# A change to a kernel

A Trainium2 kernel in raw Bass. Each change is traced through the code before it is run; then its result is given, and at the end why.

## The inputs

From the reference program:

~~~python
kernel_name = 'mk_gnn_resnorm_d1_gnn_r8_8547be'
_drawn_inputs = setup_inputs
def setup_inputs(seed: int=0):
    np.random.seed(seed)
    _w = jnp.asarray
    def _rec_inputs():
        import jax
        import jax.numpy as jnp
        _gk = jax.random.key(seed)
        x = -0.0001006 + 1 * jax.random.normal(jax.random.fold_in(_gk, 1), (12500, 96), jnp.float32)
        _s = jax.random.randint(jax.random.fold_in(_gk, 2), (200000,), 0, 12500, jnp.int32)
        _d = jax.random.randint(jax.random.fold_in(_gk, 3), (200000,), 0, 12500, jnp.int32)
        _loop = jnp.arange(12500, dtype=jnp.int32)
        src = jnp.concatenate([_s, _d, _loop])
        dst = jnp.concatenate([_d, _s, _loop])
        _o = jnp.argsort(dst, stable=True)
        src = src[_o]
        dst = dst[_o]
        edge_attr_96 = 5.93493e-05 + 1.00006 * jax.random.normal(jax.random.fold_in(_gk, 11), (412500, 96), jnp.float32)
        return (x, src, dst, edge_attr_96)
    x, src, dst, edge_attr_96 = _rec_inputs()
    def _L0_gnn_setup():
        import jax, jax.numpy as jnp
        import numpy as np
        N_NODES = 6250
        N_EDGES = 100000
        IN_DIM = 96
        NUM_HEADS = 8
        HEAD_DIM = IN_DIM // NUM_HEADS
        key = jax.random.key(seed)
        ks = jax.random.split(key, 11)
        s = 1.0 / np.sqrt(IN_DIM)
        return {'x': jax.random.normal(ks[0], (N_NODES, IN_DIM), dtype=jnp.float32), 'edge_index': jax.random.randint(ks[1], (2, N_EDGES), 0, N_NODES, dtype=jnp.int64), 'edge_attr': jax.random.normal(ks[2], (N_EDGES, IN_DIM), dtype=jnp.float32), 'Wq': jax.random.normal(ks[3], (IN_DIM, IN_DIM), dtype=jnp.float32) * s, 'bq': jax.random.normal(ks[4], (IN_DIM,), dtype=jnp.float32) * s, 'Wk': jax.random.normal(ks[5], (IN_DIM, IN_DIM), dtype=jnp.float32) * s, 'bk': jax.random.normal(ks[6], (IN_DIM,), dtype=jnp.float32) * s, 'We': jax.random.normal(ks[7], (IN_DIM, IN_DIM), dtype=jnp.float32) * s, 'be': jax.random.normal(ks[8], (IN_DIM,), dtype=jnp.float32) * s, 'Wv': jax.random.normal(ks[9], (IN_DIM, IN_DIM), dtype=jnp.float32) * s, 'bv': jax.random.normal(ks[10], (IN_DIM,), dtype=jnp.float32) * s}
    _L0_gnn_all = _L0_gnn_setup()
    _L0_gnn_in = {k: v for k, v in _L0_gnn_all.items() if k in ('Wq', 'bq', 'Wk', 'bk', 'We', 'be', 'Wv', 'bv')}
    del _L0_gnn_all
    return {'x': x, 'src': src, 'dst': dst, 'edge_attr_96': edge_attr_96, 'L0_gnn_Wq': _L0_gnn_in['Wq'], 'L0_gnn_bq': _L0_gnn_in['bq'], 'L0_gnn_Wk': _L0_gnn_in['Wk'], 'L0_gnn_bk': _L0_gnn_in['bk'], 'L0_gnn_We': _L0_gnn_in['We'], 'L0_gnn_be': _L0_gnn_in['be'], 'L0_gnn_Wv': _L0_gnn_in['Wv'], 'L0_gnn_bv': _L0_gnn_in['bv']}
def setup_inputs(seed=0):
    import zlib
    import numpy as np
    out = dict(_drawn_inputs(seed))
    spreads = {}
    factors = {}
    for name, (base, spread) in spreads.items():
        noise = np.random.default_rng([zlib.crc32(name.encode()), seed]).standard_normal(out[name].shape)
        drawn = base * np.exp(spread * noise) if base else spread * noise
        out[name] = jnp.asarray(drawn.astype(out[name].dtype))
    for name, factor in factors.items():
        out[name] = (out[name] * factor).astype(out[name].dtype)
    return out
~~~

## The kernel

This version passes the check below. Parts that the changes do not touch are left out, as marked.

~~~python
from contextlib import ExitStack
import concourse.bass as bass
from concourse import mybir
ALU = mybir.AluOpType
ACT = mybir.ActivationFunctionType
AX_X = mybir.AxisListType.X
F32 = mybir.dt.float32
BF16 = mybir.dt.bfloat16
I32 = mybir.dt.int32
I16 = mybir.dt.int16
P = 128
HEADS = 8
G = 4
CHUNK = P * G
WIN = 32
WIN_SHIFT = 5
PARTS = 3
SEL = WIN * PARTS
RING = 8
# ... lines 20 to 27 stand in the diff
        engine.wait_ge(sem, value)
def run_steps(engine, step, chunks, lag, round_values=None):
    rounds = (chunks - 1) // RING
    extra_args = () if round_values is None else (None, True)
    for s in range(RING):
        step(s, s, *extra_args)
    with engine.Fori(1, rounds) as i:
# ... lines 35 to 37 left out
        else:
            most, values = round_values(i)
            with engine.If(most > 0):
                for u in range(RING):
                    step(i * RING + u, u, values[u], True)
            with engine.Else():
                for u in range(RING):
# ... lines 45 to 50 stand in the diff
    HD = D // HEADS
    DA = D + 1
    DZ = D + HEADS
    C = (E + CHUNK - 1) // CHUNK
    FULL = E // CHUNK
    DUP = C * CHUNK - E
    NQ = 115
    NJ = FULL // NQ
    ROUNDS = (C - 1) // RING
    TILES = N // NP
    N_PAD = (N + WIN + P - 1) // P * P
# ... lines 62 to 70 stand in the diff
    base_dram = nc.dram_tensor("chunk_base", (C,), I32)
    extra_dram = nc.dram_tensor("chunk_extra_windows", (C,), I32)
    with ExitStack() as ctx:
        def sb(name, shape, dt=F32):
            return ctx.enter_context(nc.sbuf_tensor(name, shape, dt))
        def sem(name):
            return ctx.enter_context(nc.semaphore(name))
        iota_i = sb("iota_i", [P, P], I32)
        part_i = sb("part_i", [P, 1], I32)
        iota = sb("iota", [P, P])
        part = sb("part", [P, 1])
        sel_row_i = sb("sel_row_i", [P, 1], I32)
        sel_row = sb("sel_row", [P, 1])
        ident = sb("ident", [P, P])
# ... lines 85 to 91 stand in the diff
        q_out = sb("q_out", [P, 2, BATCH, PARTS, D], BF16)
        pad_rows = sb("pad_rows", [N_PAD - N, PARTS * D], BF16)
        accT = sb("accT", [P, N_PAD])
        dst_nat = accT[0:NQ, 0:NJ * CHUNK]
        dst16 = sb("dst16", [NQ, NJ * CHUNK], I16)
        dst16_end = sb("dst16_end", [1, CHUNK], I16)
        dst_end_row = sb("dst_end_row", [1, CHUNK], I32)
        dst_end = sb("dst_end", [P, G], I32)
        lohi = sb("lohi", [P, 4, NJ])
        lohi_i = sb("lohi_i", [P, 4, NJ], I32)
# ... lines 102 to 120 left out
        raw_score = sb("raw_score", [P, G * HEADS])
        score = sb("score", [P, 2, G * HEADS])
        msg = sb("msg", [P, 2, G, DZ])
        x_q_win = sb("x_q_win", [SEL, D], BF16)
        x_node_id = sb("x_node_id", [SEL, 1])
# ... lines 126 to 137 stand in the diff
        ident_step = sem("ident_step")
        ident_ready = sem("ident_ready")
        ones_ready = sem("ones_ready")
        weights_in = sem("weights_in")
        dst_in = sem("dst_in")
        ends_in = sem("ends_in")
        pad_zeroed = sem("pad_zeroed")
        x_in_landed = [sem(f"x_in_landed{i}") for i in range(2)]
        x_turned = sem("x_turned")
        x_copied = sem("x_copied")
        kvq_done = sem("kvq_done")
        kv_evac = sem("kv_evac")
# ... lines 150 to 159 stand in the diff
        node_id_ready = sem("node_id_ready")
        dst_turned = sem("dst_turned")
        rel_made = sem("rel_made")
        most_step = sem("most_step")
        most_ready = sem("most_ready")
        acc_zeroed = sem("acc_zeroed")
# ... lines 166 to 195 left out
        accP_copied = sem("accP_copied")
        acc_turned = sem("acc_turned")
        x_res_in = [sem(f"x_res_in{i}") for i in range(2)]
        z_step = sem("z_step")
        y_step = sem("y_step")
        y_attended = sem("y_attended")
        y_centred = sem("y_centred")
# ... lines 203 to 206 left out
        y_ready = sem("y_ready")
        y_stored = [sem(f"y_stored{i}") for i in range(2)]
        kv_t = kv_dram.rearrange("(p t) d -> p t d", t=TILES)
        q_t = q_dram[0:N * PARTS, :].rearrange("(p t k) d -> p t k d", t=TILES, k=PARTS)
        x_t = x.rearrange("(p t) d -> p t d", t=TILES)
        out_t = out.rearrange("(p t) d -> p t d", t=TILES)
        NODE_PARTS = [(0, NP16), (NP16, NP)]
# ... lines 214 to 218 left out
        def landed(engine, sems, c, u, per_load):
            if isinstance(c, int):
                engine.wait_ge(sems[u], per_load * (c // RING + 1))
            else:
                engine.wait_ge(sems[u], (c - u) * (per_load // RING) + per_load)
# ... lines 224 to 228 left out
        def load_most(engine, i):
            return nc.values_load_multi_w_load_instructions(
                rounds_most[0:1, bass.ds(i, 1)], engines=(engine.engine,), min_val=0, max_val=N // WIN,
                skip_runtime_bounds_check_because=IN_TAB)[1][0]
        def within(node):
            return nc.s_assert_within(node, 0, N - 1, skip_runtime_bounds_check_because=
                                      "a chunk's windows end with the one that holds its greatest destination")
# ... lines 236 to 272 stand in the diff
            sp.dma_start(base_dram[FULL:C].rearrange("(a r) -> a r", a=1), lohi_end_i[:, 0:1]).then_inc(range_stored, 16)
            sp.dma_start(extra_dram[FULL:C].rearrange("(a r) -> a r", a=1), lohi_end_i[:, 3:4]).then_inc(range_stored, 16)
# ... lines 275 to 277 left out
            sp.dma_start(base_all[:, :], base_dram.rearrange("(a c) -> a c", a=1).to_broadcast((P, C))).then_inc(tabs_in, 16)
            sp.wait_ge(dst16_made, 2)
            sp.dma_start(dst16_dram[0:FULL * CHUNK].rearrange("(q r) -> q r", q=NQ), dst16[:, :]).then_inc(dst16_stored, 16)
            sp.dma_start(dst16_dram[FULL * CHUNK:C * CHUNK].rearrange("(a r) -> a r", a=1), dst16_end[:, :]).then_inc(dst16_stored, 16)
# ... lines 282 to 289 stand in the diff
                sp.dma_start(dst_b[:, h * HALF:h * HALF + count, :], dst16_dram[bass.ds(s * CHUNK, count * CHUNK)].rearrange(
                    "(a c r) -> a c r", a=1, c=count).to_broadcast((SEL, count, CHUNK))).then_inc(dst_b_in[h], 16)
                sp.dma_start(src_idx[:, h * HALF:h * HALF + whole, :], src[bass.ds(s * CHUNK, whole * CHUNK)].rearrange(
                    "(c p g) -> p c g", p=P, g=G)).then_inc(src_idx_in[h], 16)
                if whole < count:
                    sp.dma_start(src_idx[:, h * HALF + whole, :], src[E - CHUNK:E].rearrange(
                        "(p g) -> p g", g=G)).then_inc(src_idx_in[h], 16)
            def step(s, u, base, further):
                if not isinstance(s, int) or s < C:
                    first_edge = (E - CHUNK if s == C - 1 else s * CHUNK) if isinstance(s, int) else s * CHUNK
                    if base is None:
                        base = sp.value_load(base_tab[0:1, bass.ds(s, 1)], min_val=0, max_val=N - 1)
                    used = s - (HALF if u % HALF == 0 else RING - 1)
                    at_least(sp, ea_turned, used)
                    at_least(sp, kq_done, used)
                    sp.dma_start(ea[:, u, :, :], edge_attr[bass.ds(first_edge, CHUNK), :].rearrange(
                        "(p g) d -> p g d", g=G)).then_inc(ea_in[u], 16)
                    if u % HALF == 0:
                        load_indices(s, u // HALF)
                    sp.dma_start(q_win[:, u, :], q_dram[bass.ds(base * PARTS, SEL), :]).then_inc(q_win_in[u], 16)
                if not further:
                    return
                c = s - 3
                if isinstance(s, int) and not 0 <= c < C:
                    return
                extra = sp.value_load(extra_tab[0:1, bass.ds(c, 1)], min_val=0, max_val=N // WIN)
                with sp.If(extra > 0):
                    base = sp.value_load(base_tab[0:1, bass.ds(c, 1)], min_val=0, max_val=N - 1)
                    with sp.Fori(0, extra) as j:
                        sp.wait_ge(x_load_go, 1)
                        sp.sem_clear(x_load_go)
# ... lines 321 to 346 stand in the diff
            nc.gpsimd.iota(part_i[:, :], pattern=[[0, 1]], base=0, channel_multiplier=1).then_inc(iota_made, 1)
            pool.wait_ge(iota_made, 2)
            nc.gpsimd.iota(sel_row_i[:, :], pattern=[[0, 1]], base=0,
                           channel_multiplier=(512 + PARTS - 1) // PARTS).then_inc(iota_made, 1)
            pool.wait_ge(iota_made, 3)
            nc.gpsimd.memset(xT[D:DA, :, :], 1.0).then_inc(ones_ready, 1)
            pool.wait_ge(ones_ready, 1)
            nc.gpsimd.memset(eaT[D:DA, :, :], 1.0).then_inc(ones_ready, 1)
# ... lines 355 to 366 stand in the diff
                if u % HALF == 0:
                    h = u // HALF
                    loads = 2 if isinstance(s, int) and s + HALF >= C else 1
                    pool.wait_ge(src_idx_in[h], 16 * loads)
                    pool.sem_clear(src_idx_in[h])
                for g in range(G):
                    pool.indirect_dma_start(kv[:, u, g, :], None, kv_dram[:, :],
                                            bass.IndirectOffsetOnAxis(ap=src_idx[:, u, g:g + 1], axis=0)
                                            ).then_inc(kv_in[u], 16)
            run_steps(pool, step, C, 0)
# ... lines 377 to 415 stand in the diff
                    landed(pe, ea_in, s, u, 16)
                    at_least(pe, eaT_copied, s - 1)
                    for g in range(G):
                        last = nc.tensor.transpose(eaT_ps[u % 2][0:D, g * P:(g + 1) * P], ea[:, u, g, :], ident[:, :])
                    last.then_inc(ea_turned, 1)
                c, v = s - 1, (u - 1) % RING
                if not isinstance(s, int) or 0 <= c < C:
                    pe.wait_ge(eaT_copied, c + 1)
                    at_least(pe, kqe_done, c - 1)
                    for g in range(G):
                        last = nc.tensor.matmul(e_ps[v % 2][:, g * D:(g + 1) * D], eaT[:, v % 2, g * P:(g + 1) * P],
                                                w_e[:, :], start=True, stop=True)
                    last.then_inc(e_ready, 1)
# ... lines 429 to 431 left out
                    for g in range(G):
                        last = nc.tensor.matmul(q_ps[v % 2][:, g * D:(g + 1) * D], sel[:, g, :], q_win[:, v, :],
                                                start=(g == 0), stop=(g == G - 1), skip_group_check=True)
                    last.then_inc(q_ready, 1)
                    if further:
                        extra = pe.value_load(extra_tab[0:1, bass.ds(c, 1)], min_val=0, max_val=N // WIN)
                        with pe.If(extra > 0):
                            x_sel = x_ohT[:, :].rearrange("n (p g) -> n g p", g=G)
                            with pe.Fori(0, extra) as j:
# ... lines 441 to 444 left out
                                for g in range(G):
                                    last = nc.tensor.matmul(q_ps[v % 2][:, g * D:(g + 1) * D], x_sel[:, g, :], x_q_win[:, :],
# ... lines 447 to 449 left out
                if not isinstance(s, int) or 0 <= c < C:
                    if further:
                        extra = pe.value_load(extra_tab[0:1, bass.ds(c, 1)], min_val=0, max_val=N // WIN)
                        with pe.If(extra > 0):
                            with pe.Fori(0, extra) as j:
# ... lines 455 to 458 left out
                                for g in range(G):
                                    last = nc.tensor.matmul(sum_ps[v % 2][0:DZ, 0:WIN], msg[:, v % 2, g, :], x_oh[:, g, :],
                                                            start=(g == 0), stop=(g == G - 1))
                                last.then_inc(x_sums_ready, 1)
# ... lines 463 to 466 left out
                    at_least(pe, acc_added, c - 1)
                    for g in range(G):
                        last = nc.tensor.matmul(sum_ps[v % 2][0:DZ, 0:WIN], msg[:, v % 2, g, :], oh[:, v % 2, g, :],
# ... lines 470 to 513 stand in the diff
                    act.wait_ge(ea_turned, s + 1)
                    at_least(act, e_ready, s - 1)
                    nc.scalar.copy(eaT[0:D, u % 2, :], eaT_ps[u % 2][0:D, :]).then_inc(eaT_copied, 1)
                    if u % HALF == 0:
                        landed_half(act, s, u)
                    at_least(act, ohT_built, s)
                    nc.scalar.activation(away[:, :], dst_b[:, u, :], ACT.Abs,
                                         bias=minus_id[:, bass.ds(s, 1)]).then_inc(away_done, 1)
                    act.wait_ge(away_done, s + 1)
                    at_least(act, q_ready, s - 1)
                    nc.scalar.activation(ohT[:, u % 2, :], away[:, :], ACT.Relu, bias=1.0, scale=-1.0).then_inc(ohT_built, 1)
                c, v = s - 2, (u - 2) % RING
                if not isinstance(s, int) or 0 <= c < C:
                    act.wait_ge(score_ready, c + 1)
                    at_least(act, acc_added, c - 1)
# ... lines 529 to 540 stand in the diff
                    act.wait_ge(y_stored[h], (b - h) * 16)
                nc.scalar.activation(ysq[0:NP, h, :, :], y[0:NP, h, :, :], ACT.Square).then_inc(squared, 1)
                act.wait_ge(var_ready, b + 1)
                nc.scalar.activation(stat[0:NP, h, 3, :], stat[0:NP, h, 2, :], ACT.Sqrt).then_inc(rooted, 1)
            collect(0, 0)
# ... lines 546 to 556 stand in the diff
            nc.vector.tensor_copy(iota[:, :], iota_i[:, :]).then_inc(ident_step, 1)
            nc.vector.tensor_copy(part[:, :], part_i[:, :]).then_inc(ident_step, 1)
            nc.vector.tensor_scalar(sel_row_i[:, :], sel_row_i[:, :], 9, None, ALU.logical_shift_right).then_inc(ident_step, 1)
# ... lines 560 to 617 stand in the diff
            dve.wait_ge(most_step, 1)
# ... lines 619 to 621 left out
            dve.wait_ge(rel_made, NJ + 1)
            nc.vector.tensor_scalar(minus_id[:, :], base_all[0:SEL, :], sel_row[0:SEL, 0:1], -1.0,
                                    ALU.add, ALU.mult).then_inc(node_id_ready, 1)
            rel_cg = rel[:, :].rearrange("p (c g) -> p c g", g=G)
            nc.vector.tensor_tensor(rel_cg, rel_cg, base_all[:, :].unsqueeze(2).to_broadcast((P, C, G)),
                                    ALU.subtract).then_inc(node_id_ready, 1)
# ... lines 628 to 634 stand in the diff
                    nc.vector.tensor_scalar(x_node_id[:, :], minus_id[:, bass.ds(c, 1)], -1.0, None, ALU.mult).then_inc(x_id_set, 1)
                    dve.wait_ge(x_id_set, 1)
                    dve.sem_clear(x_id_set)
                    with dve.Fori(0, extra) as j:
                        dve.sem_inc(x_load_go, 1)
                        nc.vector.tensor_scalar(x_node_id[:, :], x_node_id[:, :], float(WIN), None, ALU.add).then_inc(x_id_set, 1)
# ... lines 641 to 646 left out
            def further_sums(c, v, base):
                extra = dve.value_load(extra_tab[0:1, bass.ds(c, 1)], min_val=0, max_val=N // WIN)
                with dve.If(extra > 0):
                    nc.vector.tensor_copy(x_rel[:, :], rel[:, bass.ds(c * G, G)]).then_inc(x_rel_set, 1)
# ... lines 651 to 665 left out
            def step(s, u, base, further):
# ... lines 667 to 670 left out
                sums = not isinstance(s, int) or 0 <= n < C
# ... lines 672 to 689 left out
                if messages:
                    dve.wait_ge(exp_done, m + 1)
                    nc.vector.tensor_tensor(msg[:, um % 2, :, 0:D].rearrange("p g (h d) -> p g h d", d=HD),
                                            kv[:, um, :, D:2 * D].rearrange("p g (h d) -> p g h d", d=HD),
                                            msg[:, um % 2, :, D:DZ].unsqueeze(3).to_broadcast((P, G, HEADS, HD)),
                                            ALU.mult).then_inc(msg_ready, 1)
# ... lines 696 to 700 left out
                if sums:
# ... lines 702 to 706 left out
                    at_least(dve, acc_added, n)
                    acc = accT[0:DZ, bass.ds(base, WIN)]
                    nc.vector.tensor_tensor(acc, sum_ps[un % 2][0:DZ, 0:WIN], acc, ALU.add).then_inc(acc_added, 1)
                if scores:
                    dve.wait_ge(heads_summed, a + 1)
# ... lines 712 to 721 stand in the diff
                dve.wait_ge(z_step, 2 * b + 1)
                nc.vector.reciprocal(zi, zi).then_inc(z_step, 1)
# ... lines 724 to 730 stand in the diff
                else:
                    dve.wait_ge(x_res_in[h], (b - h) * 16 + 32)
                nc.vector.tensor_tensor(yb, yb, x_res[0:NP, h, :, :], ALU.add).then_inc(y_step, 1)
                dve.wait_ge(y_step, 4 * b + 1)
                nc.vector.tensor_reduce(mean, yb, AX_X, ALU.add).then_inc(y_step, 1)
# ... lines 736 to 742 stand in the diff
                nc.vector.tensor_scalar(stat[0:NP, h, 2, :], var, 1.0 / D, EPS_LN, ALU.mult, ALU.add).then_inc(var_ready, 1)
                dve.wait_ge(rooted, b + 1)
# ... lines 745 to 755 stand in the diff
    import numpy as _np
# ... lines 757 to 769 left out
~~~

## The check

Each version is built for the chip and then run in the instruction-level simulator with its race detector on. The run must end, and the outputs must be finite and agree with the reference within bounds. A version can fail by a data race, a semaphore race, a deadlock, NaN or inf, wrong values, a read of memory that it has not written, or a refusal by the build. The simulator fills memory that was never written with NaN and refuses most reads of bytes that still belong to an earlier tile. The race detector takes semaphore waits and drains, with what follows from them, as order. Queue order serves between TensorE's matmuls and transposes, except in the row-tile case below; on another engine it does not order a compute instruction's write after an earlier compute instruction's read, whatever the distance. It also counts as data races, when nothing orders them, two engines on one PSUM bank and 32-partition quadrant, reads included; two matmuls from different row tiles of one tiling mode into one bank and quadrant; and two Pool instructions in which different Q7 cores both read or both write the same 16 partitions, the cores being counted from each operand's start partition. A wait on an engine's compute instruction covers its earlier compute instructions. Most reads of SBUF or PSUM bytes last written under another tensor's name are refused, padding included.

## Change 1, to the kernel above

~~~diff
--- before.py
+++ after.py
@@ -20,8 +20,7 @@
 HALF = RING // 2
 NP = 125
 NP16 = 112
-BATCH = 5
-OUT_TILES = 4
+BATCH = 4
 NOWHERE = -1.0e6
 def at_least(engine, sem, value):
     if not (isinstance(value, int) and value <= 0):
@@ -45,6 +44,15 @@
                     step(i * RING + u, u, values[u], False)
     for s in range(rounds * RING, chunks + lag):
         step(s, s % RING, *extra_args)
+def run_batches(engine, step, batches, lag):
+    pairs = (batches - 5) // 2
+    for b in range(3):
+        step(b, b % 2)
+    with engine.Fori(1, 1 + pairs) as i:
+        for u in range(2):
+            step(i * 2 + 1 + u, (1 + u) % 2)
+    for b in range(3 + 2 * pairs, batches + lag):
+        step(b, b % 2)
 def gnn_kernel(nc, x, src, dst, edge_attr, Wq, bq, Wk, bk, We, be, Wv, bv, out):
     N, D = x.shape
     E = src.shape[0]
@@ -62,9 +70,10 @@
     QSCALE = float(HD) ** -0.5
     EPS_LN = 1e-5
     assert NQ * NJ == FULL and FULL == C - 1 and NP * TILES == N and DUP % G == 0
-    assert TILES % (4 * BATCH) == 0 and TILES % OUT_TILES == 0 and 1 << WIN_SHIFT == WIN
+    BATCHES = TILES // BATCH
+    assert TILES % BATCH == 0 and BATCHES % 2 == 1 and 1 << WIN_SHIFT == WIN
     assert N_PAD < 1 << 15 and SEL <= P
-    assert CHUNK <= 512 and OUT_TILES * DZ <= 512 and NQ * G <= 512
+    assert CHUNK <= 512 and BATCH * max(DZ, NP) <= 512 and NQ * G <= 512
     kv_dram = nc.dram_tensor("kv_table", (N, 2 * D), F32)
     q_dram = nc.dram_tensor("q_table", (N_PAD * PARTS, D), BF16)
     dst16_dram = nc.dram_tensor("dst_by_chunk", (C * CHUNK,), I16)
@@ -85,7 +94,7 @@
         w_kvq = sb("w_kvq", [DA, 3 * D])
         w_e = sb("w_e", [DA, D])
         x_in = sb("x_in", [P, 2, BATCH, D])
-        xT = sb("xT", [DA, 2, P])
+        xT = sb("xT", [DA, 2, BATCH * NP])
         kv_out = sb("kv_out", [P, 2, BATCH, 2 * D])
         q_f = sb("q_f", [P, 2, BATCH, D])
         q_rest = sb("q_rest", [P, BATCH, D])
@@ -126,12 +135,12 @@
         x_ohT = sb("x_ohT", [SEL, CHUNK], BF16)
         x_rel = sb("x_rel", [P, G])
         x_oh = sb("x_oh", [P, G, WIN])
-        accP = sb("accP", [DZ, 2, OUT_TILES, NP])
-        x_res = sb("x_res", [P, 2, OUT_TILES, D])
-        y = sb("y", [P, 2, OUT_TILES, D])
-        ysq = sb("ysq", [P, 2, OUT_TILES, D])
-        z_inv = sb("z_inv", [P, 2, OUT_TILES, HEADS])
-        stat = sb("stat", [P, 2, 4, OUT_TILES])
+        accP = sb("accP", [DZ, 2, BATCH, NP])
+        x_res = sb("x_res", [P, 2, BATCH, D])
+        y = sb("y", [P, 2, BATCH, D])
+        ysq = sb("ysq", [P, 2, BATCH, D])
+        z_inv = sb("z_inv", [P, 2, BATCH, HEADS])
+        stat = sb("stat", [P, 2, 4, BATCH])
         bank = [ctx.enter_context(nc.psum_tensor(f"bank{i}", [P, 512], F32)) for i in range(8)]
         eaT_ps, e_ps, q_ps, sum_ps = bank[0:2], bank[2:4], bank[4:6], bank[6:8]
         iota_made = sem("iota_made")
@@ -150,10 +159,12 @@
         q_evac = sem("q_evac")
         q_split = sem("q_split")
         q_parts_ready = sem("q_parts_ready")
+        pad_stored = sem("pad_stored")
         tables_stored = [sem(f"tables_stored{i}") for i in range(2)]
         range_step = sem("range_step")
         range_ready = sem("range_ready")
         range_stored = sem("range_stored")
+        dst_float = sem("dst_float")
         dst16_made = sem("dst16_made")
         dst16_stored = sem("dst16_stored")
         tabs_in = sem("tabs_in")
@@ -236,37 +247,28 @@
         block = ctx.enter_context(nc.Block())
         @block.sync
         def _(sp):
+            def load_x(b, h):
+                for lo, hi in NODE_PARTS:
+                    sp.dma_start(x_in[lo:hi, h, :, :], x_t[lo:hi, bass.ds(b * BATCH, BATCH), :]).then_inc(x_in_landed[h], 16)
+            load_x(0, 0)
+            load_x(1, 1)
             sp.dma_start(dst_nat.bitcast(I32), dst[0:FULL * CHUNK].rearrange("(q r) -> q r", q=NQ)).then_inc(dst_in, 16)
             sp.dma_start(dst_end_row[:, :], dst[E - CHUNK:E].rearrange("(a r) -> a r", a=1)).then_inc(ends_in, 16)
             sp.dma_start(dst_end[:, :], dst[E - CHUNK:E].rearrange("(p g) -> p g", g=G)).then_inc(ends_in, 16)
-            for k, (w, b) in enumerate(((Wk, bk), (Wv, bv), (Wq, bq))):
-                sp.dma_start(w_kvq[0:D, k * D:(k + 1) * D], w[:, :]).then_inc(weights_in, 16)
-                sp.dma_start(w_kvq[D:DA, k * D:(k + 1) * D],
-                             b.rearrange("(a d) -> a d", a=1)).then_inc(weights_in, 16)
-            sp.dma_start(w_e[0:D, :], We[:, :]).then_inc(weights_in, 16)
-            sp.dma_start(w_e[D:DA, :], be.rearrange("(a d) -> a d", a=1)).then_inc(weights_in, 16)
-            def load_x(b, h):
-                for lo, hi in NODE_PARTS:
-                    sp.dma_start(x_in[lo:hi, h, :, :], x_t[lo:hi, bass.ds(b * BATCH, BATCH), :]).then_inc(x_in_landed[h], 16)
-            def store_tables(b, h):
-                sp.wait_ge(kv_evac, (b + 1) * BATCH)
-                sp.wait_ge(q_parts_ready, b + 1)
-                for lo, hi in NODE_PARTS:
-                    sp.dma_start(kv_t[lo:hi, bass.ds(b * BATCH, BATCH), :], kv_out[lo:hi, h, :, :]).then_inc(tables_stored[h], 16)
-                    sp.dma_start(q_t[lo:hi, bass.ds(b * BATCH, BATCH), :, :], q_out[lo:hi, h, :, :, :]).then_inc(tables_stored[h], 16)
-            load_x(0, 0)
-            load_x(1, 1)
-            batches = TILES // BATCH
-            with sp.Fori(0, batches // 2 - 1) as i:
-                for h in range(2):
-                    b = i * 2 + h
-                    sp.wait_ge(x_turned, (b + 1) * BATCH)
+            def node_batch(b, h):
+                if not isinstance(b, int) or b + 2 < BATCHES:
+                    sp.wait_ge(x_turned, b + 1)
                     load_x(b + 2, h)
-                    store_tables(b, h)
-            for h in range(2):
-                store_tables(batches - 2 + h, h)
+                if not isinstance(b, int) or b >= 1:
+                    m, hm = b - 1, 1 - h
+                    sp.wait_ge(kv_evac, b * BATCH)
+                    sp.wait_ge(q_parts_ready, b)
+                    for lo, hi in NODE_PARTS:
+                        sp.dma_start(kv_t[lo:hi, bass.ds(m * BATCH, BATCH), :], kv_out[lo:hi, hm, :, :]).then_inc(tables_stored[hm], 16)
+                        sp.dma_start(q_t[lo:hi, bass.ds(m * BATCH, BATCH), :, :], q_out[lo:hi, hm, :, :, :]).then_inc(tables_stored[hm], 16)
             sp.wait_ge(pad_zeroed, 1)
-            sp.dma_start(q_dram[N * PARTS:N_PAD * PARTS, :].rearrange("(n k) d -> n (k d)", k=PARTS), pad_rows[:, :]).then_inc(tables_stored[0], 16)
+            sp.dma_start(q_dram[N * PARTS:N_PAD * PARTS, :].rearrange("(n k) d -> n (k d)", k=PARTS), pad_rows[:, :]).then_inc(pad_stored, 16)
+            run_batches(sp, node_batch, BATCHES, 1)
             sp.wait_ge(range_ready, 1)
             sp.dma_start(base_dram[0:FULL].rearrange("(q j) -> q j", j=NJ), lohi_i[0:NQ, 0, :]).then_inc(range_stored, 16)
             sp.dma_start(extra_dram[0:FULL].rearrange("(q j) -> q j", j=NJ), lohi_i[0:NQ, 3, :]).then_inc(range_stored, 16)
@@ -282,8 +284,9 @@
             sp.wait_ge(dst16_stored, 32)
             sp.wait_ge(tabs_in, 48)
             sp.wait_ge(most_ready, 1)
-            sp.wait_ge(tables_stored[0], 16 * (4 * batches // 2 + 1))
-            sp.wait_ge(tables_stored[1], 16 * (4 * batches // 2))
+            sp.wait_ge(pad_stored, 16)
+            sp.wait_ge(tables_stored[0], 64 * ((BATCHES + 1) // 2))
+            sp.wait_ge(tables_stored[1], 64 * (BATCHES // 2))
             def load_indices(s, h):
                 count = min(HALF, C - s) if isinstance(s, int) else HALF
                 whole = count - 1 if isinstance(s, int) and s + count == C else count
@@ -321,26 +324,25 @@
                         row = within(base + (j + 1) * WIN)
                         sp.dma_start(x_q_win[:, :], q_dram[bass.ds(row * PARTS, SEL), :]).then_inc(x_q_win_in, 16)
             run_steps(sp, step, C, 3, lambda i: (load_most(sp, i), load_bases(sp, i * RING)))
-            out_batches = TILES // OUT_TILES
             def load_res(b, h):
                 for lo, hi in NODE_PARTS:
-                    sp.dma_start(x_res[lo:hi, h, :, :], x_t[lo:hi, bass.ds(b * OUT_TILES, OUT_TILES), :]).then_inc(x_res_in[h], 16)
+                    sp.dma_start(x_res[lo:hi, h, :, :], x_t[lo:hi, bass.ds(b * BATCH, BATCH), :]).then_inc(x_res_in[h], 16)
             def store_y(b, h):
                 sp.wait_ge(y_ready, b + 1)
                 for lo, hi in NODE_PARTS:
-                    sp.dma_start(out_t[lo:hi, bass.ds(b * OUT_TILES, OUT_TILES), :], ysq[lo:hi, h, :, :]).then_inc(y_stored[h], 16)
+                    sp.dma_start(out_t[lo:hi, bass.ds(b * BATCH, BATCH), :], ysq[lo:hi, h, :, :]).then_inc(y_stored[h], 16)
             load_res(0, 0)
             load_res(1, 1)
-            with sp.Fori(0, (out_batches - 3) // 2) as i:
+            with sp.Fori(0, (BATCHES - 3) // 2) as i:
                 for h in range(2):
                     store_y(i * 2 + h, h)
                     load_res(i * 2 + h + 2, h)
-            store_y(out_batches - 3, 0)
-            load_res(out_batches - 1, 0)
-            store_y(out_batches - 2, 1)
-            store_y(out_batches - 1, 0)
-            sp.wait_ge(y_stored[0], 32 * ((out_batches + 1) // 2))
-            sp.wait_ge(y_stored[1], 32 * (out_batches // 2))
+            store_y(BATCHES - 3, 0)
+            load_res(BATCHES - 1, 0)
+            store_y(BATCHES - 2, 1)
+            store_y(BATCHES - 1, 0)
+            sp.wait_ge(y_stored[0], 32 * ((BATCHES + 1) // 2))
+            sp.wait_ge(y_stored[1], 32 * (BATCHES // 2))
         @block.gpsimd
         def _(pool):
             nc.gpsimd.iota(iota_i[:, :], pattern=[[1, P]], base=0, channel_multiplier=0).then_inc(iota_made, 1)
@@ -355,12 +357,17 @@
             pool.wait_ge(ones_ready, 2)
             nc.gpsimd.memset(pad_rows[:, :], 0.0).then_inc(pad_zeroed, 1)
             pool.wait_ge(pad_zeroed, 1)
-            pool.wait_ge(dst_turned, NJ)
+            nc.gpsimd.memset(accT[:, NJ * CHUNK:N_PAD], 0.0).then_inc(acc_zeroed, 1)
+            pool.wait_ge(acc_zeroed, 1)
+            pool.wait_ge(dst_in, 16)
+            nc.gpsimd.tensor_copy(dst_nat, dst_nat.bitcast(I32)).then_inc(dst_float, 1)
+            pool.wait_ge(dst_float, 1)
+            nc.gpsimd.tensor_copy(dst16[:, :], dst_nat).then_inc(dst16_made, 1)
             pool.wait_ge(dst16_made, 1)
-            nc.gpsimd.memset(accT[:, :], 0.0).then_inc(acc_zeroed, 1)
-            batches = TILES // BATCH
-            pool.wait_ge(tables_stored[0], 16 * (4 * batches // 2 + 1))
-            pool.wait_ge(tables_stored[1], 16 * (4 * batches // 2))
+            pool.wait_ge(ends_in, 32)
+            nc.gpsimd.tensor_copy(dst16_end[:, :], dst_end_row[:, :]).then_inc(dst16_made, 1)
+            pool.wait_ge(tables_stored[0], 64 * ((BATCHES + 1) // 2))
+            pool.wait_ge(tables_stored[1], 64 * (BATCHES // 2))
             def step(s, u):
                 at_least(pool, msg_ready, s - RING + 1)
                 pool.sem_inc(slots_taken, 1)
@@ -377,39 +384,36 @@
         @block.tensor
         def _(pe):
             pe.wait_ge(ident_ready, 1)
-            pe.wait_ge(range_step, 1)
+            pe.wait_ge(ones_ready, 2)
+            pe.wait_ge(weights_in, 16 * 8)
+            def node_batch(b, h):
+                if not isinstance(b, int) or b < BATCHES:
+                    if isinstance(b, int):
+                        pe.wait_ge(x_in_landed[h], 32 * (b // 2 + 1))
+                    else:
+                        pe.wait_ge(x_in_landed[h], (b - h) * 16 + 32)
+                    at_least(pe, x_copied, b - 1)
+                    for j in range(BATCH):
+                        last = nc.tensor.transpose(bank[h][0:D, j * NP:(j + 1) * NP], x_in[0:NP, h, j, :],
+                                                   ident[0:NP, 0:NP])
+                    last.then_inc(x_turned, 1)
+                if not isinstance(b, int) or b >= 1:
+                    pe.wait_ge(x_copied, b)
+                    for j in range(BATCH):
+                        t = (b - 1) * BATCH + j
+                        at_least(pe, q_evac, t - BATCH + 1)
+                        nc.tensor.matmul(bank[2 + j][0:NP, 0:3 * D], xT[:, 1 - h, j * NP:(j + 1) * NP], w_kvq[:, :],
+                                         start=True, stop=True).then_inc(kvq_done, 1)
+            run_batches(pe, node_batch, BATCHES, 1)
+            pe.wait_ge(dst_float, 1)
             for j in range(NJ):
                 at_least(pe, rel_made, j - 1)
                 rows = dst_nat[:, j * CHUNK:(j + 1) * CHUNK].rearrange("q (p g) -> q g p", g=G)
                 for g in range(G):
                     last = nc.tensor.transpose(bank[6 + j % 2][:, g * NQ:(g + 1) * NQ], rows[:, g, :], ident[0:NQ, 0:NQ])
                 last.then_inc(dst_turned, 1)
-            pe.wait_ge(ones_ready, 2)
-            pe.wait_ge(weights_in, 16 * 8)
-            def product(t, k):
-                pe.wait_ge(x_copied, t + 1)
-                at_least(pe, kv_evac, t - 1)
-                at_least(pe, q_evac, t - 1)
-                nc.tensor.matmul(bank[2 + k % 2][0:NP, 0:3 * D], xT[:, k % 2, 0:NP], w_kvq[:, :],
-                                 start=True, stop=True).then_inc(kvq_done, 1)
-            pair = 2 * BATCH
-            def node_pair(i):
-                for k in range(pair):
-                    t = i * pair + k
-                    h, j = k // BATCH, k % BATCH
-                    if j == 0:
-                        pe.wait_ge(x_in_landed[h], i * 32 + 32)
-                    at_least(pe, x_copied, t - 1)
-                    nc.tensor.transpose(bank[k % 2][0:D, 0:NP], x_in[0:NP, h, j, :],
-                                        ident[0:NP, 0:NP]).then_inc(x_turned, 1)
-                    if not (isinstance(t, int) and t == 0):
-                        product(t - 1, k - 1 + pair)
-            node_pair(0)
-            with pe.Fori(1, TILES // pair) as i:
-                node_pair(i)
-            product(TILES - 1, TILES - 1)
-            pe.wait_ge(kv_evac, TILES)
             pe.wait_ge(q_evac, TILES)
+            pe.wait_ge(rel_made, NJ + 1)
             pe.wait_ge(most_ready, 1)
             def step(s, u, _, further):
                 if not isinstance(s, int) or s < C:
@@ -470,44 +474,41 @@
                                                 start=(g == 0), stop=(g == G - 1))
                     last.then_inc(sums_ready, 1)
             run_steps(pe, step, C, 3, lambda i: (load_most(pe, i), [None] * RING))
-            out_batches = TILES // OUT_TILES
             def turn_back(b, h):
                 pe.wait_ge(accP_copied, b + 1)
                 at_least(pe, y_attended, b - 1)
-                for j in range(OUT_TILES):
+                for j in range(BATCH):
                     last = nc.tensor.transpose(bank[h][0:NP, j * DZ:(j + 1) * DZ], accP[:, h, j, :], ident[0:DZ, 0:DZ])
                 last.then_inc(acc_turned, 1)
             turn_back(0, 0)
             turn_back(1, 1)
-            with pe.Fori(1, out_batches // 2) as i:
+            with pe.Fori(1, BATCHES // 2) as i:
                 for h in range(2):
                     turn_back(i * 2 + h, h)
-            turn_back(out_batches - 1, 0)
+            turn_back(BATCHES - 1, 0)
         @block.scalar
         def _(act):
-            def node_tile(t, k):
-                act.wait_ge(x_turned, t + 1)
-                at_least(act, kvq_done, t - 1)
-                nc.scalar.copy(xT[0:D, k % 2, 0:NP], bank[k % 2][0:D, 0:NP]).then_inc(x_copied, 1)
-            def node_kv(t, k, stores):
-                h, j = (k // BATCH) % 2, k % BATCH
-                act.wait_ge(kvq_done, t + 1)
-                if j == 0:
-                    at_least(act, tables_stored[h], stores)
-                nc.scalar.copy(kv_out[0:NP, h, j, :], bank[2 + k % 2][0:NP, 0:2 * D]).then_inc(kv_evac, 1)
-            pair = 2 * BATCH
-            for k in range(pair):
-                node_tile(k, k)
-                if k >= 1:
-                    node_kv(k - 1, k - 1, 0)
-            with act.Fori(1, TILES // pair) as i:
-                for k in range(pair):
-                    node_tile(i * pair + k, k)
-                    if k == 0:
-                        node_kv(i * pair - 1, pair - 1, 0)
-                    else:
-                        node_kv(i * pair + k - 1, k - 1, i * 64)
-            node_kv(TILES - 1, pair - 1, 0)
+            for k, (w, b) in enumerate(((Wk, bk), (Wv, bv), (Wq, bq))):
+                act.dma_start(w_kvq[0:D, k * D:(k + 1) * D], w[:, :]).then_inc(weights_in, 16)
+                act.dma_start(w_kvq[D:DA, k * D:(k + 1) * D],
+                              b.rearrange("(a d) -> a d", a=1)).then_inc(weights_in, 16)
+            act.dma_start(w_e[0:D, :], We[:, :]).then_inc(weights_in, 16)
+            act.dma_start(w_e[D:DA, :], be.rearrange("(a d) -> a d", a=1)).then_inc(weights_in, 16)
+            def node_batch(b, h):
+                if not isinstance(b, int) or b < BATCHES:
+                    act.wait_ge(x_turned, b + 1)
+                    at_least(act, kvq_done, (b - 1) * BATCH)
+                    nc.scalar.copy(xT[0:D, h, :], bank[h][0:D, 0:BATCH * NP]).then_inc(x_copied, 1)
+                if not isinstance(b, int) or b >= 1:
+                    m, hm = b - 1, 1 - h
+                    for j in range(BATCH):
+                        act.wait_ge(kvq_done, m * BATCH + j + 1)
+                        if j == 0 and not isinstance(b, int) or isinstance(b, int) and m >= 2:
+                            act.wait_ge(tables_stored[hm], (m - hm) * 32)
+                        nc.scalar.copy(kv_out[0:NP, hm, j, :], bank[2 + j][0:NP, 0:2 * D]).then_inc(kv_evac, 1)
+                        nc.scalar.activation(q_f[0:NP, hm, j, :], bank[2 + j][0:NP, 2 * D:3 * D], ACT.Copy,
+                                             scale=QSCALE).then_inc(q_evac, 1)
+            run_batches(act, node_batch, BATCHES, 1)
             act.wait_ge(node_id_ready, 1)
             def step(s, u):
                 if not isinstance(s, int) or s < C:
@@ -529,12 +530,11 @@
                     nc.scalar.activation(msg[:, v % 2, :, D:DZ],
                                          score[:, v % 2, :].rearrange("p (g h) -> p g h", g=G), ACT.Exp).then_inc(exp_done, 1)
             run_steps(act, step, C, 2)
-            out_batches = TILES // OUT_TILES
             acc_cols = accT[0:DZ, 0:N].rearrange("f (p t) -> f t p", t=TILES)
             act.wait_ge(acc_added, C)
             def collect(b, h):
                 at_least(act, acc_turned, b - 1)
-                nc.scalar.copy(accP[:, h, :, :], acc_cols[:, bass.ds(b * OUT_TILES, OUT_TILES), :]).then_inc(accP_copied, 1)
+                nc.scalar.copy(accP[:, h, :, :], acc_cols[:, bass.ds(b * BATCH, BATCH), :]).then_inc(accP_copied, 1)
             def norm(b, h):
                 act.wait_ge(y_centred, b + 1)
                 if isinstance(b, int) and b >= 2 or not isinstance(b, int):
@@ -546,11 +546,11 @@
             for b in range(2):
                 collect(b + 1, 1 - b)
                 norm(b, b)
-            with act.Fori(1, out_batches // 2) as i:
+            with act.Fori(1, BATCHES // 2) as i:
                 for h in range(2):
                     collect(i * 2 + h + 1, 1 - h)
                     norm(i * 2 + h, h)
-            norm(out_batches - 1, 0)
+            norm(BATCHES - 1, 0)
         @block.vector
         def _(dve):
             dve.wait_ge(iota_made, 3)
@@ -560,58 +560,59 @@
             dve.wait_ge(ident_step, 3)
             nc.vector.tensor_copy(sel_row[:, :], sel_row_i[:, :]).then_inc(ident_step, 1)
             nc.vector.tensor_tensor(ident[:, :], iota[:, :], part[:, 0:1].to_broadcast((P, P)), ALU.is_equal).then_inc(ident_ready, 1)
-            dve.wait_ge(dst_in, 16)
-            nc.vector.tensor_copy(dst_nat, dst_nat.bitcast(I32)).then_inc(range_step, 1)
-            dve.wait_ge(range_step, 1)
+            def node_batch(b, h):
+                q, rest = q_f[0:NP, h, :, :], q_rest[0:NP, :, :]
+                parts = [q_out[0:NP, h, :, i, :] for i in range(PARTS)]
+                dve.wait_ge(q_evac, (b + 1) * BATCH)
+                if not isinstance(b, int) or b >= 2:
+                    dve.wait_ge(tables_stored[h], (b - h) * 32)
+                nc.vector.tensor_copy(parts[0], q).then_inc(q_split, 1)
+                dve.wait_ge(q_split, b * 3 + 1)
+                at_least(dve, q_parts_ready, b)
+                nc.vector.tensor_tensor(rest, q, parts[0], ALU.subtract).then_inc(q_split, 1)
+                dve.wait_ge(q_split, b * 3 + 2)
+                nc.vector.tensor_copy(parts[1], rest).then_inc(q_split, 1)
+                dve.wait_ge(q_split, b * 3 + 3)
+                nc.vector.tensor_tensor(parts[2], rest, parts[1], ALU.subtract).then_inc(q_parts_ready, 1)
+            def node_batch(b, h):
+                q, rest = q_f[0:NP, h, :, :], q_rest[0:NP, :, :]
+                parts = [q_out[0:NP, h, :, i, :] for i in range(PARTS)]
+                dve.wait_ge(q_evac, (b + 1) * BATCH)
+                if not isinstance(b, int) or b >= 2:
+                    dve.wait_ge(tables_stored[h], (b - h) * 32)
+                nc.vector.tensor_copy(parts[0], q).then_inc(q_split, 1)
+                dve.wait_ge(q_split, b * 3 + 1)
+                at_least(dve, q_parts_ready, b)
+                nc.vector.tensor_tensor(rest, q, parts[0], ALU.subtract).then_inc(q_split, 1)
+                dve.wait_ge(q_split, b * 3 + 2)
+                nc.vector.tensor_copy(parts[1], rest).then_inc(q_split, 1)
+                dve.wait_ge(q_split, b * 3 + 3)
+                nc.vector.tensor_tensor(parts[2], rest, parts[1], ALU.subtract).then_inc(q_parts_ready, 1)
+            dve.wait_ge(dst_float, 1)
             rows = dst_nat.rearrange("q (j r) -> q j r", j=NJ)
             nc.vector.tensor_reduce(lohi[0:NQ, 0, :], rows, AX_X, ALU.min).then_inc(range_step, 1)
             nc.vector.tensor_reduce(lohi[0:NQ, 1, :], rows, AX_X, ALU.max).then_inc(range_step, 1)
             dve.wait_ge(ends_in, 32)
             nc.vector.tensor_reduce(lohi_end[:, 0:1], dst_end_row[:, :], AX_X, ALU.min).then_inc(range_step, 1)
             nc.vector.tensor_reduce(lohi_end[:, 1:2], dst_end_row[:, :], AX_X, ALU.max).then_inc(range_step, 1)
-            dve.wait_ge(range_step, 5)
+            dve.wait_ge(range_step, 4)
             nc.vector.tensor_copy(lohi_i[0:NQ, 0, :], lohi[0:NQ, 0, :]).then_inc(range_step, 1)
             nc.vector.tensor_tensor(lohi_i[0:NQ, 2, :], lohi[0:NQ, 1, :], lohi[0:NQ, 0, :], ALU.subtract).then_inc(range_step, 1)
             nc.vector.tensor_copy(lohi_end_i[:, 0:1], lohi_end[:, 0:1]).then_inc(range_step, 1)
             nc.vector.tensor_tensor(lohi_end_i[:, 2:3], lohi_end[:, 1:2], lohi_end[:, 0:1], ALU.subtract).then_inc(range_step, 1)
+            dve.wait_ge(range_step, 8)
+            nc.vector.tensor_scalar(lohi_i[0:NQ, 3, :], lohi_i[0:NQ, 2, :], WIN_SHIFT, None, ALU.logical_shift_right).then_inc(range_step, 1)
             dve.wait_ge(range_step, 9)
-            nc.vector.tensor_scalar(lohi_i[0:NQ, 3, :], lohi_i[0:NQ, 2, :], WIN_SHIFT, None, ALU.logical_shift_right).then_inc(range_step, 1)
-            dve.wait_ge(range_step, 10)
             nc.vector.tensor_scalar(lohi_end_i[:, 3:4], lohi_end_i[:, 2:3], WIN_SHIFT, None, ALU.logical_shift_right).then_inc(range_ready, 1)
-            nc.vector.tensor_copy(dst16[:, :], dst_nat).then_inc(dst16_made, 1)
-            nc.vector.tensor_copy(dst16_end[:, :], dst_end_row[:, :]).then_inc(dst16_made, 1)
+            run_batches(dve, node_batch, BATCHES, 0)
             rel_v = rel[:, 0:FULL * G].rearrange("p (q j g) -> p q j g", j=NJ, g=G)
             for j in range(NJ):
                 dve.wait_ge(dst_turned, j + 1)
                 ps = bank[6 + j % 2][:, 0:G * NQ].rearrange("p (g q) -> p q g", g=G)
                 nc.vector.tensor_copy(rel_v[:, :, j, :], ps).then_inc(rel_made, 1)
             nc.vector.tensor_copy(rel[:, FULL * G:C * G], dst_end[:, :]).then_inc(rel_made, 1)
-            def node_q(t, k, stores, splits):
-                h, j = k // BATCH, k % BATCH
-                dve.wait_ge(kvq_done, t + 1)
-                dve.wait_ge(kv_evac, t + 1)
-                nc.vector.tensor_scalar(q_f[0:NP, h, j, :], bank[2 + k % 2][0:NP, 2 * D:3 * D], QSCALE, None,
-                                        ALU.mult).then_inc(q_evac, 1)
-                if j == BATCH - 1:
-                    q, rest = q_f[0:NP, h, :, :], q_rest[0:NP, :, :]
-                    parts = [q_out[0:NP, h, :, i, :] for i in range(PARTS)]
-                    done = (t + 1 - BATCH) // BATCH * 3 if isinstance(t, int) else splits
-                    dve.wait_ge(q_evac, t + 1)
-                    at_least(dve, tables_stored[h], stores)
-                    nc.vector.tensor_copy(parts[0], q).then_inc(q_split, 1)
-                    dve.wait_ge(q_split, done + 1)
-                    at_least(dve, q_parts_ready, done // 3)
-                    nc.vector.tensor_tensor(rest, q, parts[0], ALU.subtract).then_inc(q_split, 1)
-                    dve.wait_ge(q_split, done + 2)
-                    nc.vector.tensor_copy(parts[1], rest).then_inc(q_split, 1)
-                    dve.wait_ge(q_split, done + 3)
-                    nc.vector.tensor_tensor(parts[2], rest, parts[1], ALU.subtract).then_inc(q_parts_ready, 1)
-            pair = 2 * BATCH
-            for k in range(pair):
-                node_q(k, k, 0, 0)
-            with dve.Fori(1, TILES // pair) as i:
-                for k in range(pair):
-                    node_q(i * pair + k, k, i * 64, i * 6 + k // BATCH * 3)
+            dve.wait_ge(dst16_made, 1)
+            nc.vector.memset(accT[:, 0:NJ * CHUNK], 0.0).then_inc(acc_zeroed, 1)
             dve.wait_ge(tabs_in, 48)
             nc.vector.tensor_reduce(round_most[:, :], extra_tab[:, 0:ROUNDS * RING].rearrange("a (i c) -> a i c", c=RING),
                                     AX_X, ALU.max).then_inc(most_step, 1)
@@ -628,7 +629,7 @@
             dve.wait_ge(node_id_ready, 2)
             nc.vector.memset(rel[0:DUP // G, FULL * G:C * G], NOWHERE).then_inc(node_id_ready, 1)
             dve.wait_ge(node_id_ready, 3)
-            dve.wait_ge(acc_zeroed, 1)
+            dve.wait_ge(acc_zeroed, 2)
             def further_q(c, v):
                 extra = dve.value_load(extra_tab[0:1, bass.ds(c, 1)], min_val=0, max_val=N // WIN)
                 with dve.If(extra > 0):
@@ -712,10 +713,9 @@
                     at_least(dve, exp_done, a - 1)
                     nc.vector.tensor_scalar(score[:, ua % 2, :], raw_score[:, :], -5.0, 5.0, ALU.max, ALU.min).then_inc(score_ready, 1)
             run_steps(dve, step, C, 4, lambda i: (load_most(dve, i), load_bases(dve, i * RING - 4)))
-            out_batches = TILES // OUT_TILES
             def finish(b, h):
                 dve.wait_ge(acc_turned, b + 1)
-                sums = bank[h][0:NP, 0:OUT_TILES * DZ].rearrange("p (j f) -> p j f", f=DZ)
+                sums = bank[h][0:NP, 0:BATCH * DZ].rearrange("p (j f) -> p j f", f=DZ)
                 zi, yb = z_inv[0:NP, h, :, :], y[0:NP, h, :, :]
                 mean, var = stat[0:NP, h, 0, :], stat[0:NP, h, 1, :]
                 nc.vector.tensor_scalar(zi, sums[:, :, D:DZ], 1e-6, None, ALU.add).then_inc(z_step, 1)
@@ -724,7 +724,7 @@
                 dve.wait_ge(z_step, 2 * b + 2)
                 nc.vector.tensor_tensor(yb.rearrange("p j (h d) -> p j h d", d=HD),
                                         sums[:, :, 0:D].rearrange("p j (h d) -> p j h d", d=HD),
-                                        zi.unsqueeze(3).to_broadcast((NP, OUT_TILES, HEADS, HD)), ALU.mult).then_inc(y_attended, 1)
+                                        zi.unsqueeze(3).to_broadcast((NP, BATCH, HEADS, HD)), ALU.mult).then_inc(y_attended, 1)
                 dve.wait_ge(y_attended, b + 1)
                 if isinstance(b, int):
                     dve.wait_ge(x_res_in[h], 32 * (b // 2 + 1))
@@ -736,7 +736,7 @@
                 dve.wait_ge(y_step, 4 * b + 2)
                 nc.vector.tensor_scalar(mean, mean, 1.0 / D, None, ALU.mult).then_inc(y_step, 1)
                 dve.wait_ge(y_step, 4 * b + 3)
-                nc.vector.tensor_tensor(yb, yb, mean.unsqueeze(2).to_broadcast((NP, OUT_TILES, D)), ALU.subtract).then_inc(y_centred, 1)
+                nc.vector.tensor_tensor(yb, yb, mean.unsqueeze(2).to_broadcast((NP, BATCH, D)), ALU.subtract).then_inc(y_centred, 1)
                 dve.wait_ge(squared, b + 1)
                 nc.vector.tensor_reduce(var, ysq[0:NP, h, :, :], AX_X, ALU.add).then_inc(y_step, 1)
                 dve.wait_ge(y_step, 4 * b + 4)
@@ -745,11 +745,11 @@
                 nc.vector.reciprocal(stat[0:NP, h, 1, :], stat[0:NP, h, 3, :]).then_inc(std_inverted, 1)
                 dve.wait_ge(std_inverted, b + 1)
                 nc.vector.tensor_tensor(ysq[0:NP, h, :, :], yb,
-                                        stat[0:NP, h, 1, :].unsqueeze(2).to_broadcast((NP, OUT_TILES, D)), ALU.mult).then_inc(y_ready, 1)
-            with dve.Fori(0, out_batches // 2) as i:
+                                        stat[0:NP, h, 1, :].unsqueeze(2).to_broadcast((NP, BATCH, D)), ALU.mult).then_inc(y_ready, 1)
+            with dve.Fori(0, BATCHES // 2) as i:
                 for h in range(2):
                     finish(i * 2 + h, h)
-            finish(out_batches - 1, 0)
+            finish(BATCHES - 1, 0)
 _INS = ['x', 'src', 'dst', 'edge_attr_96', 'L0_gnn_Wq', 'L0_gnn_bq', 'L0_gnn_Wk', 'L0_gnn_bk',
         'L0_gnn_We', 'L0_gnn_be', 'L0_gnn_Wv', 'L0_gnn_bv']
 def kernel(**inputs):
~~~

### Trace

1. The diff, in order.
 - Constants: BATCH goes from 5 to 4, and OUT_TILES (4) is folded into it. BATCHES = 100/4 = 25.
 - `run_batches` is new.
 - Buffers: `xT` becomes [97, 2, 500]. The batch buffers shrink.
 - Semaphores: `pad_stored` and `dst_float` are new.
 - SP: x loads come first, the stores go into `node_batch`, and the pad store gets its own semaphore.
 - Pool: it zeroes the tail of `accT`, converts dst to float in place, and makes `dst16` and `dst16_end`.
 - PE: four transposes go into bank[h] and four products into banks 2 to 5. The dst transposes move after them.
 - ACT: it issues the weight DMAs, copies 500 columns, and evacuates both kv and q.
 - DVE: it splits q, with `node_batch` defined twice. `range_step` counts drop by one, and it zeroes the head of `accT`.
 - Final phase: OUT_TILES is renamed only (4, 25 batches).

2. Loop bounds. `pairs = (25 - 5) // 2` = 10. The prologue runs b = 0, 1, 2. The loop i = 1..10 gives b = 3, 4 up to 21, 22, and the epilogue starts at 23. With lag 1 it ends at 25, with lag 0 at 24. The parity `(1 + u) % 2` is 1 for b = 3 and 0 for b = 4, which matches. Inside the loop SP always loads b+2, at most batch 24, tiles 96..99, so in bounds.

3. Space and operands. `xT` gains 372·2·4 = 2976 bytes per partition. The five batch buffers lose 768 + 1536 + 768 + 384 + 1152 = 4608, so usage falls. In PSUM, 4·125 = 500 fp32 fit a bank, a product has 288 columns, and the final phase has 4·104 = 416. Pool's new operands are all SBUF. ACT reads PSUM and writes SBUF, which is legal.

4. x_in. Each batch puts two DMAs, 32, on `x_in_landed[h]`. PE at b = 3 waits (3−1)·16+32 = 64, two batches of parity 1. At b = 24 it waits 32·13 = 416. Can a later load meet the wait early? No: `sp.wait_ge(x_turned, b + 1)` precedes load b+2, and it also covers the slot's last read.

5. Banks 0 and 1, and xT. PE rewrites bank[h] after `at_least(pe, x_copied, b - 1)`, so batch b−2 has been copied. ACT rewrites xT[h] after `at_least(act, kvq_done, (b - 1) * BATCH)`: at b = 2 that is 4, all of batch 0's products. At b = 25 PE waits `x_copied` 25 before the products of batch 24. The ones row, partition 96, is set over all of `xT` by the unchanged memset. `pe.wait_ge(ones_ready, 2)` stands before the first product, and ACT writes rows 0..95 only.

6. Banks 2 to 5. Tile t uses bank 2+j and waits `q_evac` ≥ t−3, so tile t−4's q read is done. The kv read of that tile comes earlier on ACT, and a wait on an engine's compute instruction covers its earlier compute instructions. Does anyone else touch these banks? DVE's former read of the q columns is gone, so PE and ACT alone use them. By the Trainium skill's PSUM page a shared bank and quadrant must be kept apart by semaphores, and `kvq_done` with `q_evac` does that in both directions.

7. kv_out, q_f and q_out. Batch m overwrites half hm. By Python's precedence the ACT condition is (j == 0 and loop) or (int and m >= 2); the loop starts at m = 2, so every reuse waits. The value (m−hm)·32 is 64 for m = 2 or 3 and 768 for m = 24, twelve earlier batches of 64. Four DMAs make 64 per batch, and the next store of that half needs this batch's `kv_evac`, so no other increment can fill in. For q_f, the store of m−2 followed `sp.wait_ge(q_parts_ready, b)`, after DVE's reads of it. DVE's q_out wait, (b−h)·32, has the same sums.

8. The q split on DVE. `q_split` gains three per batch, so b·3+1, +2, +3 are exact. `q_rest` is rewritten after `q_parts_ready` ≥ b, the last reader of batch b−1, and the middle copy was waited for by b·3+3 of that batch. The second `node_batch` repeats the first and emits nothing by itself.

9. Stores and totals. At b SP stores m = b−1 after `kv_evac` b·4 and `q_parts_ready` b. Half 0 has 13 batches, 832 = 64·13; half 1 has 12, 768. Both SP and Pool wait for exactly these. The pad rows go to `pad_stored`, waited before SP's q_win loads. Pool gathers only from `kv_dram`, so it needs no pad wait.

10. Cycle question: can ACT, SP, DVE and PE block each other? ACT at b needs the store of batch b−3, which SP makes at b−2. That needs `x_turned` b−1 and DVE's batch b−3, which rests on ACT at b−2. PE's load of batch b also comes from SP at b−2, before that iteration's stores. All dependences point to earlier iterations. DVE's start needs Pool's `dst_float`, and Pool needs only early SP DMAs. PE reaches the dst transposes after the node batches, and DVE reads them after its own batches. `range_ready` precedes DVE's batches. No cycle is left.

11. dst and accT. NJ·CHUNK = 7·512 = 3584, and N_PAD = 12544. The dst DMA and Pool's first memset touch disjoint columns. Pool converts after `dst_in` 16; DVE and PE read after `dst_float`. DVE's memset of columns 0..3583 overwrites bytes with three readers: its own reductions (`range_step` 4), PE (all `dst_turned` up to 7), and Pool's int16 copy (`dst16_made` 1). Each is waited for on DVE. Could `dst16_made` 1 come from the end row? No, Pool waits for the first before issuing the second. `acc_zeroed` 2 requires both memsets, and Pool's wait for 1 precedes anything that lets DVE add.

12. Counters. `range_step` now takes 2+2 = 4, then 8, then 9, as written. `weights_in` receives 6+2 DMAs, 128. Pool's consecutive writes start at partition 0 or, for the ones, at 96; wherever the start partition changes, a wait stands between the two.

13. Handing the banks to the main loop. Banks 0 and 1 are free by `x_copied` 25, banks 2 to 5 by `q_evac` 100, and banks 6 and 7 by `rel_made` 8, whose earlier seven are the bank reads. The removed `kv_evac` wait is covered by step 6.

14. Forecast. No fault was found. The riskiest new access is DVE's memset over dst's float copy, closed by `dve.wait_ge(dst16_made, 1)` after the `dst_turned` waits. Next is the reuse of banks 2 to 5, closed by `at_least(pe, q_evac, t - BATCH + 1)`. A pass is expected; what remains is in unprinted lines, which the diff does not alter.

Verdict before the run: it passes the check (chance of passing: 88 in 100).

### Result

The version passed the check.

## Why change 1 passed

A near version failed with a data race:

~~~text
RaceCondition: Single-core race (core 0)
WRITE(accT) without proper synchronization with prior op READ(accT) which is Pool instruction #14, but this WRITE is only synchronized with Pool instructions through #13.
Prior Instruction I-1953 :  PL TensorCopy wait:S[dst_float]>=1 out=[dt.int16@dst16_set:[[3584, 115], [1, 3584]]] in=[dt.float32@accT_set:[[12544, 115], [1, 3584]]]  update:S[dst16_made]++1
Current Instruction I-5338 : DVE Memset out=[dt.float32@accT_set:[[12544, 128], [1, 3584]]] mode=Const constant=0  update:S[acc_zeroed]++1
~~~

From that version to this one:

~~~diff
--- before.py
+++ after.py
@@ -575,4 +575,18 @@
                 dve.wait_ge(q_split, b * 3 + 3)
                 nc.vector.tensor_tensor(parts[2], rest, parts[1], ALU.subtract).then_inc(q_parts_ready, 1)
+            def node_batch(b, h):
+                q, rest = q_f[0:NP, h, :, :], q_rest[0:NP, :, :]
+                parts = [q_out[0:NP, h, :, i, :] for i in range(PARTS)]
+                dve.wait_ge(q_evac, (b + 1) * BATCH)
+                if not isinstance(b, int) or b >= 2:
+                    dve.wait_ge(tables_stored[h], (b - h) * 32)
+                nc.vector.tensor_copy(parts[0], q).then_inc(q_split, 1)
+                dve.wait_ge(q_split, b * 3 + 1)
+                at_least(dve, q_parts_ready, b)
+                nc.vector.tensor_tensor(rest, q, parts[0], ALU.subtract).then_inc(q_split, 1)
+                dve.wait_ge(q_split, b * 3 + 2)
+                nc.vector.tensor_copy(parts[1], rest).then_inc(q_split, 1)
+                dve.wait_ge(q_split, b * 3 + 3)
+                nc.vector.tensor_tensor(parts[2], rest, parts[1], ALU.subtract).then_inc(q_parts_ready, 1)
             dve.wait_ge(dst_float, 1)
             rows = dst_nat.rearrange("q (j r) -> q j r", j=NJ)
@@ -598,4 +612,5 @@
                 nc.vector.tensor_copy(rel_v[:, :, j, :], ps).then_inc(rel_made, 1)
             nc.vector.tensor_copy(rel[:, FULL * G:C * G], dst_end[:, :]).then_inc(rel_made, 1)
+            dve.wait_ge(dst16_made, 1)
             nc.vector.memset(accT[:, 0:NJ * CHUNK], 0.0).then_inc(acc_zeroed, 1)
             dve.wait_ge(tabs_in, 48)
~~~

The place where the near version broke is the zeroing of `accT`, whose head now falls to DVE. Its columns 0 to 3583 hold the destinations as floats. Pool's `nc.gpsimd.tensor_copy(dst16[:, :], dst_nat)` reads them, and DVE's `nc.vector.memset(accT[:, 0:NJ * CHUNK], 0.0)` then overwrites them.

DVE's wait for `dst_float` orders it after the float conversion only. Its `dst_turned` waits cover PE's transposes. Neither covers the later int16 copy. `dve.wait_ge(dst16_made, 1)` closes that gap. The first increment can only be the int16 copy's, because Pool waits for it before it issues the `dst16_end` copy.

The near version lacked that wait, and its message names this pair: Pool #14, a TensorCopy that reads `accT` into `dst16` and updates `dst16_made`, against I-5338, the DVE Memset of 3584 columns. DVE was synchronized only through Pool #13, likely the float conversion. The rule, from the check, is that an order between two engines must follow from semaphore waits or drains.

The other differing hunk repeats `node_batch` with the same text and adds no instruction. Before change 1, Pool itself did the zeroing, after its own `dst16_made` and `dst_turned` waits.

PSUM reuse also holds: `at_least(pe, q_evac, t - BATCH + 1)` follows both ACT reads of tile t − 4.

The trace in hindsight. The forecast was right. Step 11 decided it: it lists the three readers of the overwritten bytes and finds the `dst16_made` wait that the near version lacks.

Step 10 has one false statement, "All dependences point to earlier iterations". ACT's `act.wait_ge(x_turned, b + 1)` and SP's same wait are for PE's transposes of the same b, and ACT's `kvq_done` waits for batch b − 1 are for products that PE issues in the same b. DVE's `q_evac` wait for its batch b is even for copies that ACT makes at b + 1. These do not close a cycle, since PE at b needs `x_copied` b, made by ACT at b − 1, and ACT at b + 1 needs DVE, through SP's stores, only up to batch b − 2, so the step's conclusion stands.

The run settles that no deadlock or race appears in the simulator. It settles nothing about the chip.

To carry over. When zeroing of a reused buffer moves to another engine, list every reader of the old bytes and check that the new writer waits for each of them; here a wait for the float conversion did not cover the int16 copy after it.
